# A change to a kernel

A Trainium2 kernel in raw Bass. Each change is traced through the code before it is run; then its result is given, and at the end why.

## The inputs

From the reference program:

~~~python
kernel_name = 'mk_macaron_d1_jaxref_r4_fb0402'
_drawn_inputs = setup_inputs
def setup_inputs(seed: int=0):
    np.random.seed(seed)
    _w = jnp.asarray
    def _L0_attn_setup():
        import jax, jax.numpy as jnp
        import numpy as np
        DIM_EMB = 256
        NUM_HEADS = 16
        DIM_HEAD = DIM_EMB // NUM_HEADS
        key = jax.random.key(seed)
        k1, k2, k3 = jax.random.split(key, 3)
        x = jax.random.normal(k1, (4, 512, DIM_EMB), dtype=jnp.float32)
        w_qkv = jax.random.normal(k2, (3 * NUM_HEADS * DIM_HEAD, DIM_EMB), dtype=jnp.float32) * DIM_EMB ** (-0.5)
        w_out = jax.random.normal(k3, (DIM_EMB, NUM_HEADS * DIM_HEAD), dtype=jnp.float32) * (NUM_HEADS * DIM_HEAD) ** (-0.5)
        return {'x': x, 'w_qkv': w_qkv, 'w_out': w_out}
    _L0_attn_in = _L0_attn_setup()
    def _L0_ffn_setup():
        import jax, jax.numpy as jnp
        import numpy as np
        BLOCK = 16
        _GRID = jnp.array([0.0, 0.5, 1.0, 1.5, 2.0, 3.0, 4.0, 6.0], dtype=jnp.float32)
        _MID = jnp.array([0.25, 0.75, 1.25, 1.75, 2.5, 3.5, 5.0], dtype=jnp.float32)
        def fp4_quant_dequant(x):
            shape = x.shape
            xb = x.reshape(shape[:-1] + (shape[-1] // BLOCK, BLOCK))
            scale = jnp.max(jnp.abs(xb), axis=-1, keepdims=True) / 6.0
            scale = jnp.maximum(scale, jnp.float32(1e-12))
            xn = xb / scale
            idx = jnp.searchsorted(_MID, jnp.abs(xn))
            q = _GRID[idx] * jnp.sign(xn) * scale
            return q.reshape(shape)
        def fp4_linear(x, w):
            xq = fp4_quant_dequant(x)
            wq = fp4_quant_dequant(w)
            return jnp.einsum('bsk,nk->bsn', xq, wq)
        key = jax.random.key(seed)
        k1, k2, k3, k4 = jax.random.split(key, 4)
        H, I = (256, 704)
        x = jax.random.normal(k1, (4, 1024, H), dtype=jnp.float32)
        w_gate = jax.random.normal(k2, (I, H), dtype=jnp.float32) * 0.02
        w_up = jax.random.normal(k3, (I, H), dtype=jnp.float32) * 0.02
        w_down = jax.random.normal(k4, (H, I), dtype=jnp.float32) * 0.02
        return {'x': x, 'w_gate': w_gate, 'w_up': w_up, 'w_down': w_down}
    _L0_ffn_in = _L0_ffn_setup()
    _d = {'L0_attn_x': _L0_attn_in['x'], 'L0_attn_w_qkv': _L0_attn_in['w_qkv'], 'L0_attn_w_out': _L0_attn_in['w_out'], 'L0_ffn_w_gate': _L0_ffn_in['w_gate'], 'L0_ffn_w_up': _L0_ffn_in['w_up'], 'L0_ffn_w_down': _L0_ffn_in['w_down']}
    _x0 = _d['L0_attn_x']
    _d['L0_attn_x'] = jax.random.normal(jax.random.fold_in(jax.random.key(seed), 1), (4, 2048, 256), dtype=_x0.dtype)
    del _x0
    return _d
def setup_inputs(seed=0):
    import zlib
    import numpy as np
    out = dict(_drawn_inputs(seed))
    spreads = {}
    factors = {}
    for name, (base, spread) in spreads.items():
        noise = np.random.default_rng([zlib.crc32(name.encode()), seed]).standard_normal(out[name].shape)
        drawn = base * np.exp(spread * noise) if base else spread * noise
        out[name] = jnp.asarray(drawn.astype(out[name].dtype))
    for name, factor in factors.items():
        out[name] = (out[name] * factor).astype(out[name].dtype)
    return out
~~~

## The kernel

This version passes the check below. Parts that the changes do not touch are left out, as marked.

~~~python
from contextlib import ExitStack
import numpy as np
import concourse.bass as bass
from concourse import mybir
ALU = mybir.AluOpType
ACT = mybir.ActivationFunctionType
AX = mybir.AxisListType
F32 = mybir.dt.float32
BF16 = mybir.dt.bfloat16
I32 = mybir.dt.int32
P = 128
D = 256
I = 704
H = 16
DH = 16
B, S = 4, 2048
KT = S // P
NT = B * KT
KD = D // P
FC = 6
BLK = 16
HW = I // 2
LAST = I - (FC - 1) * P
# ... lines 24 to 26 left out
SHRINK = 1.0 + 2.0**-22
TINY = 1e-12
def blocks_of(ap):
    return ap.rearrange("p (b k) -> p b k", k=BLK)
def spread(scale, width):
    return scale.unsqueeze(2).broadcast_to([P, width // BLK, BLK])
def staged(eng, step, n, back, ahead, unroll=2):
    lo = -(-(back + 2) // unroll) * unroll
    hi = lo + (n - ahead - lo) // unroll * unroll
    for i in range(-ahead, lo):
        step(i, i % unroll, lambda k, i=i: 0 <= i + k < n)
    with eng.Fori(lo, hi - unroll + 1, unroll) as i:
        for u in range(unroll):
            step(i + u, u, lambda k: True)
    for i in range(hi, n + back):
        step(i, i % unroll, lambda k, i=i: 0 <= i + k < n)
# ... lines 43 to 46 left out
PAIRS = 6 * DH
# ... lines 48 to 63 left out
def weights_phase(nc, m, x, w_qkv, w_out, w_gate, w_up, w_down):
    GU = 2 * I // P
    W1, W2 = GU * D, KD * I
    with ExitStack() as ctx:
        def sb(name, shape, dt=F32):
            return ctx.enter_context(nc.sbuf_tensor(name, shape, dt))
        def sem(name):
            return ctx.enter_context(nc.semaphore(name))
        raw = sb("w_raw", [P, W1 + W2])
        gu, dn = raw[:, 0:W1], raw[:, W1:W1 + W2]
        gu3 = gu.rearrange("p (r d) -> p r d", d=D)
        dn3 = dn.rearrange("p (r i) -> p r i", i=I)
        qkv_raw = sb("qkv_raw", [P, 6, D])
        out_raw = sb("out_raw", [P, KD, D])
# ... lines 78 to 81 left out
        ps = ctx.enter_context(nc.psum_tensor("w_ps", [P, 8, 512], F32))
        gate_loaded, ffn_loaded, proj_loaded = sem("gate_w_loaded"), sem("ffn_w_loaded"), sem("proj_w_loaded")
        half = I - (I // P) * P
        full = I // P
        x_loaded = [sem(f"x_loaded{b}") for b in range(B)]
        ident_zero, ident_ready = sem("ident_zero"), sem("ident_ready")
        dve_step = sem("w_dve_step")
        ROUNDERS = 8
        gu_quantised, dn_step = sem("gate_up_quantised"), sem("w_down_step")
        DN_STEPS = 3
        turned, kept = sem("w_turned"), sem("w_kept")
        jobs = []
        for k in range(KD):
# ... lines 95 to 98 left out
            jobs.append(([out_raw[:, j, k * P:(k + 1) * P] for j in range(KD)], m.w_outT[:, k, :], P))
        first_quantised = len(jobs)
        for k in range(KD):
# ... lines 102 to 106 left out
        for c in range(FC):
            rows = P if c < FC - 1 else LAST
            jobs.append(([dn3[:, j, c * P:c * P + rows] for j in range(KD)], m.w_dnT[0:rows, c, :], rows))
        with nc.Block() as block:
            @block.sync
            def _(sp):
                sp.dma_start(gu3[:, 0:full, :], w_gate[0:full * P, :].rearrange("(r p) d -> p r d", p=P)).then_inc(gate_loaded, 16)
                sp.dma_start(gu3[0:half, full, :], w_gate[full * P:I, :]).then_inc(ffn_loaded, 16)
                sp.dma_start(gu3[half:P, full, :], w_up[0:half, :]).then_inc(ffn_loaded, 16)
                sp.dma_start(gu3[:, full + 1:GU, :], w_up[half:I, :].rearrange("(r p) d -> p r d", p=P)).then_inc(ffn_loaded, 16)
# ... lines 117 to 122 left out
            def _(pool):
                nc.gpsimd.memset(m.ident[:], 0.0).then_inc(ident_zero, 1)
                nc.gpsimd.memset(m.ident_bf[:], 0.0).then_inc(ident_zero, 1)
                pool.wait_ge(ident_zero, 2)
                for t in (m.ident, m.ident_bf):
# ... lines 128 to 131 left out
                nc.gpsimd.tensor_tensor(s_dn, s_dn, r_dn, ALU.add).then_inc(dn_step, 1)
# ... lines 133 to 135 left out
                nc.gpsimd.tensor_tensor(blocks_of(dn), blocks_of(s_dn), spread(scale[:, W1 // BLK:], W2), ALU.mult).then_inc(dn_step, 1)
            @block.tensor
            def _(pe):
                pe.wait_ge(ident_ready, 2)
                pe.wait_ge(proj_loaded, 32)
                for j, (pieces, _, rows) in enumerate(jobs):
# ... lines 142 to 147 left out
                    for k, piece in enumerate(pieces):
                        last = nc.tensor.transpose(ps[0:rows, j % 8, k * P:(k + 1) * P], piece, m.ident[:])
                    last.then_inc(turned, 1)
            @block.scalar
            def _(act):
                for j, (pieces, to, rows) in enumerate(jobs):
                    act.wait_ge(turned, j + 1)
                    nc.scalar.copy(to, ps[0:rows, j % 8, 0:len(pieces) * P]).then_inc(kept, 1)
            @block.vector
            def _(dve):
                n = [0]
                def link(ins):
                    n[0] += 1
                    ins.then_inc(dve_step, 1)
# ... lines 162 to 167 stand in the diff
                dve.wait_ge(ffn_loaded, 64)
                link(nc.vector.tensor_reduce(amax[:, W0 // BLK:], blocks_of(raw[:, W0:]), AX.X, ALU.max, apply_absolute_value=True))
                nc.vector.tensor_scalar(scale[:], amax[:], 1.0 / 6.0, TINY, ALU.mult, ALU.max).then_inc(dve_step, 1)
                n[0] += 1
                link(nc.vector.tensor_scalar(inv[:], amax[:], SHRINK / 6.0, TINY, ALU.mult, ALU.max))
                link(nc.vector.reciprocal(inv[:], inv[:]))
                link(nc.vector.tensor_tensor(blocks_of(scaled), blocks_of(raw[:]), spread(inv[:], W), ALU.mult))
                link(nc.vector.tensor_scalar(rounder.bitcast(I32), scaled.bitcast(I32), EXPONENT, None, ALU.bitwise_and))
                link(nc.vector.tensor_scalar(rounder, rounder, 1.0, ROUNDER, ALU.max, ALU.mult))
                link(nc.vector.tensor_tensor(scaled[:, 0:W1], scaled[:, 0:W1], rounder[:, 0:W1], ALU.add))
                link(nc.vector.tensor_tensor(scaled[:, 0:W1], scaled[:, 0:W1], rounder[:, 0:W1], ALU.subtract))
                nc.vector.tensor_tensor(blocks_of(gu), blocks_of(scaled[:, 0:W1]), spread(scale[:, 0:W1 // BLK], W1), ALU.mult).then_inc(gu_quantised, 1)
                for b in range(B):
                    dve.wait_ge(x_loaded[b], 16)
                    for t in range(b * KT, (b + 1) * KT):
                        nc.vector.bn_stats(m.stats[:, t, :], m.x[:, t, :])
def norm_phase(nc, m, tag):
    with ExitStack() as ctx:
        def sb(name):
            return ctx.enter_context(nc.sbuf_tensor(f"{name}_{tag}", [P, NT], F32))
# ... lines 188 to 191 left out
        mean_e, m2_e, mean_o, m2_o = (m.stats[:, :, k] for k in (1, 2, 4, 5))
        with nc.Block() as block:
            @block.vector
            def _(dve):
# ... lines 196 to 200 left out
                link(nc.vector.tensor_tensor(mean[:], mean_e, mean_o, ALU.add))
                link(nc.vector.tensor_scalar(mean[:], mean[:], -0.5, None, ALU.mult))
                link(nc.vector.tensor_tensor(diff[:], mean_e, mean_o, ALU.subtract))
                link(nc.vector.tensor_tensor(diff[:], diff[:], diff[:], ALU.mult))
                link(nc.vector.tensor_tensor(var[:], m2_e, m2_o, ALU.add))
                link(nc.vector.scalar_tensor_tensor(out=var[:], in0=diff[:], scalar=D / 4.0, in1=var[:], op0=ALU.mult, op1=ALU.add))
                link(nc.vector.tensor_scalar(var[:], var[:], 1.0 / D, EPS, ALU.mult, ALU.add))
                dve.wait_ge(rooted, 1)
                link(nc.vector.reciprocal(m.rstd[:], root[:]))
                link(nc.vector.tensor_tensor(corr[:], var[:], m.rstd[:], ALU.mult))
                link(nc.vector.tensor_tensor(corr[:], corr[:], m.rstd[:], ALU.mult))
                link(nc.vector.tensor_scalar(corr[:], corr[:], -0.5, 1.5, ALU.mult, ALU.add))
                link(nc.vector.tensor_tensor(m.rstd[:], m.rstd[:], corr[:], ALU.mult))
                link(nc.vector.tensor_tensor(m.shift[:], mean[:], m.rstd[:], ALU.mult))
# ... lines 215 to 217 left out
                nc.scalar.activation(root[:], var[:], ACT.Sqrt).then_inc(rooted, 1)
def ffn_phase(nc, m, tag, out):
    with ExitStack() as ctx:
        def sb(name, shape, dt=F32):
            return ctx.enter_context(nc.sbuf_tensor(f"{name}_{tag}", shape, dt))
        def sem(name):
            return ctx.enter_context(nc.semaphore(f"{name}_{tag}"))
        def bank(name, shape):
            return ctx.enter_context(nc.psum_tensor(f"{name}_{tag}", shape, F32))
        XB, HB = D // BLK, I // BLK
        z, zs, zq = (sb(n, [P, 2, D]) for n in ("z", "z_scaled", "z_quant"))
        zM, zr = (sb(n, [P, D]) for n in ("z_rounder", "z_rounded"))
        zamax = sb("z_amax", [P, XB])
        zscale, zinv = (sb(n, [P, 2, XB]) for n in ("z_scale", "z_inv"))
# ... lines 232 to 252 stand in the diff
        H_STEPS = 8
        gate = ps_gu[:, 0:2, 0:HW]
# ... lines 255 to 275 stand in the diff
                        nc.scalar.activation(z[:, q, :], m.x[:, i + 4, :], ACT.Identity,
                                             bias=m.shift[:, bass.ds(i + 4, 1)], scale=m.rstd[:, bass.ds(i + 4, 1)]).then_inc(z_ready, 1)
                    if live(0):
                        act.wait_ge(gu_done, i + 1)
# ... lines 280 to 299 stand in the diff
                            dve.wait_ge(pool_z, (i + 2) * PZ_STEPS)
                        nc.vector.tensor_scalar(zscale[:, 1 - q, :], zamax[:], SHRINK / 6.0, TINY, ALU.mult, ALU.max).then_inc(z_step, 1)
                    if z3:
                        dve.wait_ge(z_step, (i + 3) * Z_STEPS + 2)
                        nc.vector.reciprocal(zinv[:, 1 - q, :], zscale[:, 1 - q, :]).then_inc(z_step, 1)
                    if here:
# ... lines 306 to 313 stand in the diff
                    if here:
                        link(2)
                        if live(-2):
                            dve.wait_ge(hq_ready, i - 1)
                        nc.vector.tensor_scalar(hscale[:, q, :], hamax[:], SHRINK / 6.0, TINY, ALU.mult, ALU.max).then_inc(h_step, 1)
                    if here:
                        link(3)
                        nc.vector.reciprocal(hinv[:], hscale[:, q, :]).then_inc(h_step, 1)
                    if here:
                        link(4)
                        nc.vector.tensor_tensor(blocks_of(hs[:, q, :]), blocks_of(h[:]), spread(hinv[:], I), ALU.mult).then_inc(h_step, 1)
                    if z3:
                        dve.wait_ge(z_scaled, i + 4)
                        if live(2):
                            dve.wait_ge(pool_z, (i + 2) * PZ_STEPS + 2)
                        nc.vector.tensor_scalar(zM[:].bitcast(I32), zs[:, 1 - q, :].bitcast(I32), EXPONENT, None, ALU.bitwise_and).then_inc(m_step, 1)
                    if here:
                        link(5)
                        nc.vector.tensor_scalar(hM[:, q, :].bitcast(I32), hs[:, q, :].bitcast(I32), EXPONENT, None, ALU.bitwise_and).then_inc(h_step, 1)
                    if z3:
                        dve.wait_ge(m_step, (i + 3) * M_STEPS + 1)
                        nc.vector.tensor_scalar(zM[:], zM[:], 1.0, ROUNDER, ALU.max, ALU.mult).then_inc(m_step, 1)
                    if here:
                        link(6)
                        nc.vector.tensor_scalar(hM[:, q, :], hM[:, q, :], 1.0, ROUNDER, ALU.max, ALU.mult).then_inc(h_step, 1)
# ... lines 339 to 345 stand in the diff
                    if live(3):
                        pool.wait_ge(z_step, (i + 4) * Z_STEPS)
                        nc.gpsimd.tensor_tensor(blocks_of(zs[:, 1 - q, :]), blocks_of(z[:, 1 - q, :]), spread(zinv[:, 1 - q, :], D), ALU.mult).then_inc(z_scaled, 1)
                        pool.wait_ge(m_step, (i + 4) * M_STEPS)
                        nc.gpsimd.tensor_tensor(zr[:], zs[:, 1 - q, :], zM[:], ALU.add).then_inc(pool_z, 1)
                        pool.wait_ge(pool_z, (i + 3) * PZ_STEPS + 1)
                        nc.gpsimd.tensor_tensor(zr[:], zr[:], zM[:], ALU.subtract).then_inc(pool_z, 1)
                        pool.wait_ge(pool_z, (i + 3) * PZ_STEPS + 2)
                        if live(1):
                            pool.wait_ge(zT_turned, i + 2)
                        nc.gpsimd.tensor_tensor(blocks_of(zq[:, 1 - q, :]), blocks_of(zr[:]), spread(zscale[:, 1 - q, :], D), ALU.mult).then_inc(pool_z, 1)
                    if live(0):
                        pool.wait_ge(h_step, (i + 1) * H_STEPS)
                        if live(-1):
                            pool.wait_ge(hq_ready, i)
                        nc.gpsimd.tensor_tensor(hr[:], hs[:, q, :], hM[:, q, :], ALU.subtract).then_inc(hr_ready, 1)
# ... lines 362 to 375 stand in the diff
                def step(i, q, live):
# ... lines 377 to 389 stand in the diff
                        if live(-1):
                            pe.wait_ge(h_step, (i - 1) * H_STEPS + 1)
                        for k in range(KD):
                            for c in range(4):
                                last = nc.tensor.matmul(ps_gu[:, c, 0:HW], zT[:, q, k * P:(k + 1) * P],
                                                        m.w_guT[:, k, c * HW:(c + 1) * HW], start=(k == 0), stop=(k == KD - 1))
# ... lines 396 to 411 stand in the diff
                    G = 4
                    result = out.rearrange("b (p k) d -> b p k d", k=KT)
                    with sp.Fori(0, B) as b:
                        for j in range(KT // G):
                            sp.wait_ge(x_done, b * KT + (j + 1) * G)
                            sp.dma_start(result[b, :, j * G:(j + 1) * G, :],
                                         m.x[:, bass.ds(b * KT + j * G, G), :]).then_inc(stored, 16)
                    sp.wait_ge(stored, 16 * NT // G)
def project_phase(nc, m):
    C = 4
    NC = NT // C
    W = C * P
    MAX_FROM = NC // 2
    DUOS = 2 * KT // (NC - MAX_FROM)
    with ExitStack() as ctx:
        def sb(name, shape, dt=F32):
            return ctx.enter_context(nc.sbuf_tensor(name, shape, dt))
        def sem(name):
            return ctx.enter_context(nc.semaphore(name))
        y = sb("y", [P, C, D])
        yT = sb("yT", [P, 2, KD, W])
        parts = sb("qk_parts", [P, 2, 3, 4, W], BF16)
        rest = sb("qk_rest", [P, 4, W])
        ps_T = ctx.enter_context(nc.psum_tensor("ps_yT", [P, KD, W], F32))
        ps_qk = ctx.enter_context(nc.psum_tensor("ps_qk", [P, 4, W], F32))
        ps_v = ctx.enter_context(nc.psum_tensor("ps_v", [P, C, D], F32))
        y_ready, y_turned, yT_kept = sem("y_ready"), sem("y_turned"), sem("yT_kept")
        qk_done, v_done, v_kept = sem("qk_done"), sem("v_done"), sem("v_kept")
        high, rested, middle, low = sem("high_part"), sem("rest_ready"), sem("middle_part"), sem("low_part")
        parts_stored = [sem("parts_stored0"), sem("parts_stored1")]
        STORES = 6
        duo_full, duo_used = sem("duo_full"), sem("duo_used")
        def chunks(eng, step):
            for i in range(-2, C):
                step(i, i % 2, lambda k, i=i: 0 <= i + k < NC, False)
            for lo, hi, maxima in ((C, MAX_FROM, False), (MAX_FROM, NC - 2, True)):
                with eng.Fori(lo, hi - 1, 2) as i:
                    for u in range(2):
                        step(i + u, u, lambda k: True, maxima)
            for i in range(NC - 2, NC + 2):
                step(i, i % 2, lambda k, i=i: 0 <= i + k < NC, i < NC)
        with nc.Block() as block:
            @block.scalar
            def _(act):
                def step(i, q, live, maxima):
                    if live(1):
                        act.wait_ge(y_turned, i + 2)
                        if live(-1):
                            act.wait_ge(v_done, i)
                        nc.scalar.copy(yT[:, 1 - q], ps_T[:]).then_inc(yT_kept, 1)
                    if live(-1):
                        act.wait_ge(rested, i)
                        nc.scalar.copy(parts[:, 1 - q, 1], rest[:]).then_inc(middle, 1)
                    if live(2):
                        if live(1):
                            act.wait_ge(y_turned, i + 2)
                        for j in range(C):
                            t = (i + 2) * C + j
                            last = nc.scalar.activation(y[:, j, :], m.x[:, t, :], ACT.Identity,
                                                        bias=m.shift[:, bass.ds(t, 1)], scale=m.rstd[:, bass.ds(t, 1)])
                        last.then_inc(y_ready, 1)
                    if live(0):
                        act.wait_ge(qk_done, i + 1)
                        if live(-2):
                            act.wait_ge(parts_stored[q], (i // 2) * (16 * STORES) if isinstance(i, int) else (i - q) * (8 * STORES))
                        nc.scalar.copy(parts[:, q, 0], ps_qk[:]).then_inc(high, 1)
                chunks(act, step)
            @block.tensor
            def _(pe):
                def duo(i, r, live):
# ... lines 482 to 487 left out
                    for e in range(2):
                        kb = 2 * (r % 2) + e
                        last = nc.tensor.matmul(ps_T[:, e, :], m.Q0[0:PAIRS, bass.ds((i - MAX_FROM) * (DUOS // 2 * P) + r // 2 * P, P)],
                                                m.K0[0:PAIRS, kb * W:(kb + 1) * W], start=True, stop=True)
                    last.then_inc(duo_full, 1)
                def step(i, q, live, maxima):
                    if live(1):
                        pe.wait_ge(y_ready, i + 2)
                        if live(0):
                            pe.wait_ge(yT_kept, i + 1)
                        for j in range(C):
                            for k in range(KD):
                                last = nc.tensor.transpose(ps_T[:, k, j * P:(j + 1) * P], y[:, j, k * P:(k + 1) * P], m.ident[:])
                        last.then_inc(y_turned, 1)
                    if live(0):
                        pe.wait_ge(yT_kept, i + 1)
                        if live(-1):
                            pe.wait_ge(rested, i)
                        for f in range(4):
                            for k in range(KD):
                                last = nc.tensor.matmul(ps_qk[:, f, :], m.w_qkvT[:, k, f * P:(f + 1) * P], yT[:, q, k, :],
                                                        start=(k == 0), stop=(k == KD - 1))
                            if f == 3:
                                last.then_inc(qk_done, 1)
                            if maxima:
                                duo(i, f, live)
                        if live(-1):
                            pe.wait_ge(v_kept, i)
                        for j in range(C):
                            for k in range(KD):
                                last = nc.tensor.matmul(ps_v[:, j, :], yT[:, q, k, j * P:(j + 1) * P], m.w_qkvT[:, k, 2 * D:3 * D],
                                                        start=(k == 0), stop=(k == KD - 1))
                        last.then_inc(v_done, 1)
                        if maxima:
                            pe.wait_ge(duo_used, (i - MAX_FROM) * DUOS + DUOS)
                chunks(pe, step)
            @block.vector
            def _(dve):
                v_at = m.va.rearrange("p (b h k d) -> p b k h d", b=B, h=H, d=DH)
                def body(b, maxima):
                    for cc in range(NC // B):
                        if maxima:
                            for r in range(DUOS):
# ... lines 531 to 533 left out
                                nc.vector.tensor_reduce(at, ps_T[:], AX.X, ALU.max).then_inc(duo_used, 1)
# ... lines 535 to 539 left out
                        for j in range(C):
                            last = nc.vector.tensor_copy(v_at[:, b, cc * C + j], ps_v[:, j].rearrange("p (h d) -> p h d", d=DH))
                        last.then_inc(v_kept, 1)
# ... lines 543 to 553 left out
            def _(sp):
                def store(b):
                    for cc in range(NC // B):
                        sp.wait_ge(low, b * (NC // B) + cc + 1)
                        for s in range(2):
                            for part in range(3):
                                rows = m.qk_parts[s, part].rearrange("(b f p) t -> b p f t", b=B, p=P)
                                sp.dma_start(rows[b, :, :, cc * W:(cc + 1) * W],
# ... lines 562 to 570 left out
def attend_phase(nc, m):
# ... lines 572 to 576 left out
    STRIP = 32
# ... lines 578 to 583 left out
    with ExitStack() as ctx:
        def sb(name, shape, dt=F32):
            return ctx.enter_context(nc.sbuf_tensor(name, shape, dt))
        def sem(name):
            return ctx.enter_context(nc.semaphore(name))
        Q = [m.Q0] + [sb(f"Q{s}", [ROWS, S], BF16) for s in range(1, SLOTS)]
        K = [m.K0] + [sb(f"K{s}", [ROWS, S], BF16) for s in range(1, SLOTS)]
        V = [sb(f"V{s}", [P, KT, 32]) for s in range(SLOTS)]
        probs = sb("probs", [P, 4, HALF])
        OT = sb("OT", [P, 512])
# ... lines 594 to 599 left out
        ps_s = ctx.enter_context(nc.psum_tensor("ps_s", [P, 2, HALF], F32))
        ps_o = ctx.enter_context(nc.psum_tensor("ps_o", [P, 512], F32))
        ps_b = ctx.enter_context(nc.psum_tensor("ps_b", [P, RING, 512], F32))
        qk_loaded = [m.qk_loaded0] + [sem(f"qk_loaded{s}") for s in range(1, SLOTS)]
        v_ready, ones_set = sem("v_ready"), sem("ones_set")
        bank_full, bank_free = sem("bank_full"), sem("bank_free")
        neg_ready, neg_step, neg_loaded = sem("neg_ready"), sem("neg_step"), sem("neg_loaded")
        scored, exped, pv_done = sem("scored"), sem("exped"), sem("pv_done")
        o_kept, inv_done, rows_set = sem("o_kept"), sem("inv_done"), sem("rows_of_ones_set")
# ... lines 609 to 636 left out
        with nc.Block() as block:
# ... lines 638 to 689 left out
            def _(act):
                def keep_o(g):
# ... lines 692 to 694 left out
                    nc.scalar.copy(OT[:], ps_o[:]).then_inc(o_kept, 1)
# ... lines 696 to 707 left out
            def _(dve):
                def unit(ring, s, k):
                    n, bank = ring.next()
                    dve.wait_ge(bank_full, n + 1)
                    nc.vector.tensor_reduce(mx[:, s, k // 4, bass.ds(k % 4, 1)], ps_b[:, bank, :], AX.X, ALU.max).then_inc(bank_free, 1)
# ... lines 713 to 716 left out
                def keep_neg(ring, n):
                    at, bank = ring.next()
# ... lines 719 to 721 left out
                    nc.vector.tensor_copy(neg_T[:], ps_b[0:3 * KT, bank].bitcast(BF16)[:, 0:P]).then_inc(bank_free, 1)
                def normalise(ring, g):
                    at, bank = ring.next()
# ... lines 725 to 730 left out
                    nc.vector.tensor_tensor(to[:, g - 1], o[:, :, :, 0:DH],
                                            denom[:].unsqueeze(3).broadcast_to([P, 4, 4, DH]), ALU.mult).then_inc(bank_free, 1)
# ... lines 733 to 757 left out
            def _(pe):
                def take(ring):
                    n, bank = ring.next()
# ... lines 761 to 763 left out
                def unit(ring, n, s, k):
# ... lines 765 to 769 left out
                    bank = take(ring)
                    for j in range(0, P, STRIP):
                        last = nc.tensor.matmul(ps_b[j:j + STRIP, bank, :], Q[s][0:PAIRS, qt * P + j:qt * P + j + STRIP],
                                                K[s][0:PAIRS, kb * 512:(kb + 1) * 512], start=True, stop=True)
                    last.then_inc(bank_full, 1)
                def turn_neg(ring, n):
                    pe.wait_ge(neg_step, (n + 1) * NEG_STEPS)
                    bank = take(ring)
                    nc.tensor.transpose(ps_b[:, bank].bitcast(BF16)[:, 0:P], neg_padded[:], m.ident_bf[:]).then_inc(bank_full, 1)
                def turn_o(ring, g):
                    pe.wait_ge(o_kept, g)
                    bank = take(ring)
                    for j in range(4):
                        last = nc.tensor.transpose(ps_b[:, bank, j * P:(j + 1) * P], OT[:, j * P:(j + 1) * P], m.ident[:])
                    last.then_inc(bank_full, 1)
                def values(g, s, kt):
# ... lines 786 to 790 left out
                    for c in range(4):
                        last = nc.tensor.matmul(ps_o[32 * c:32 * c + 32, :], V[s][:, kt, :],
                                                probs[:, (2 * kt + c // 2) % 4, (c % 2) * 512:(c % 2 + 1) * 512],
                                                start=(kt == 0), stop=(kt == KT - 1))
                    last.then_inc(pv_done, 1)
                def body(g, s):
# ... lines 797 to 799 left out
                    for kt in range(KT):
                        for maxima, c in ORDER:
# ... lines 802 to 811 left out
                            for j in range(0, P, STRIP):
                                last = nc.tensor.matmul(ps_s[j:j + STRIP, half, (c % 2) * 512:(c % 2 + 1) * 512],
                                                        K[s][:, kt * P + j:kt * P + j + STRIP],
                                                        Q[s][:, c * 512:(c + 1) * 512], start=True, stop=True)
                            if c % 2:
                                last.then_inc(scored, 1)
# ... lines 818 to 834 left out
def merge_phase(nc, m):
    G = 4
    NG = NT // G
    with ExitStack() as ctx:
        def sb(name, shape, dt=F32):
            return ctx.enter_context(nc.sbuf_tensor(name, shape, dt))
        def sem(name):
            return ctx.enter_context(nc.semaphore(name))
        a = sb("a", [P, 2, G, H, DH])
        aT = sb("aT", [P, 2, G * KD, P])
        ps_T = ctx.enter_context(nc.psum_tensor("ps_aT", [P, 2, G * KD, P], F32))
        ps_y = ctx.enter_context(nc.psum_tensor("ps_y", [P, 2, G, D], F32))
        a_ready, a_turned, aT_kept = sem("a_ready"), sem("a_turned"), sem("aT_kept")
        y_done, x_done = sem("y_done"), sem("x2_done")
        with nc.Block() as block:
            @block.gpsimd
            def _(pool):
                heads = m.va.rearrange("p (b h k d) -> p b k h d", b=B, h=H, d=DH)
                def body(b):
                    for j in range(NG // B):
# ... lines 855 to 857 left out
                        for t in range(G):
                            last = nc.gpsimd.tensor_copy(a[:, j % 2, t], heads[:, b, j * G + t])
                        last.then_inc(a_ready, 1)
                batches(pool, body)
            @block.tensor
            def _(pe):
                def step(i, q, live):
                    if live(1):
                        pe.wait_ge(a_ready, i + 2)
                        if live(-1):
                            pe.wait_ge(aT_kept, i)
                        for t in range(G):
                            flat = a[:, 1 - q, t].rearrange("p h d -> p (h d)")
                            for k in range(KD):
                                last = nc.tensor.transpose(ps_T[:, 1 - q, t * KD + k, :], flat[:, k * P:(k + 1) * P], m.ident[:])
                        last.then_inc(a_turned, 1)
                    if live(0):
                        pe.wait_ge(aT_kept, i + 1)
                        if live(-2):
                            pe.wait_ge(x_done, i - 1)
                        for t in range(G):
                            for k in range(KD):
                                last = nc.tensor.matmul(ps_y[:, q, t, :], aT[:, q, t * KD + k, :], m.w_outT[:, k, :],
                                                        start=(k == 0), stop=(k == KD - 1))
                        last.then_inc(y_done, 1)
                staged(pe, step, NG, 2, 1)
            @block.scalar
            def _(act):
                def step(i, q, live):
                    if live(0):
                        act.wait_ge(a_turned, i + 1)
                        if live(-2):
                            act.wait_ge(y_done, i - 1)
                        nc.scalar.copy(aT[:, q], ps_T[:, q]).then_inc(aT_kept, 1)
                staged(act, step, NG, 2, 0)
            @block.vector
            def _(dve):
                def step(i, q, live):
                    if live(0):
                        dve.wait_ge(y_done, i + 1)
                        tiles = m.x[:, bass.ds(i * G, G), :]
                        nc.vector.tensor_tensor(tiles, ps_y[:, q], tiles, ALU.add).then_inc(x_done, 1)
                        dve.wait_ge(x_done, i + 1)
                        for t in range(G):
                            nc.vector.bn_stats(m.stats[:, i * G + t, :], m.x[:, i * G + t, :])
                staged(dve, step, NG, 2, 0)
def program(nc, x, w_qkv, w_out, w_gate, w_up, w_down, out, qk_parts):
    with ExitStack() as ctx:
        def sb(name, shape, dt=F32):
            return ctx.enter_context(nc.sbuf_tensor(name, shape, dt))
# ... lines 908 to 911 left out
        m.w_dnT = sb("w_dnT", [P, FC, D])
        m.w_qkvT = sb("w_qkvT", [P, KD, 3 * D])
        m.w_outT = sb("w_outT", [P, KD, D])
        m.ident = sb("ident", [P, P])
        m.ident_bf = sb("ident_bf", [P, P], BF16)
        m.stats = sb("stats", [P, NT, 6])
# ... lines 918 to 924 left out
        with ExitStack() as heads_only:
            m.Q0, m.K0 = (heads_only.enter_context(nc.sbuf_tensor(n, [ROWS, S], BF16)) for n in ("Q0", "K0"))
# ... lines 927 to 933 left out
def kernel(**inputs):
# ... lines 935 to 943 left out
    qk_parts = nc.dram_tensor("qk_parts_dram", (2, 3, B * H * DH, S), BF16, kind="Internal").ap()
# ... lines 945 to 947 left out
~~~

## The check

Each version is built for the chip and then run in the instruction-level simulator with its race detector on. The run must end, and the outputs must be finite and agree with the reference within bounds. A version can fail by a data race, a semaphore race, a deadlock, NaN or inf, wrong values, a read of memory that it has not written, or a refusal by the build. The simulator fills memory that was never written with NaN and refuses most reads of bytes that still belong to an earlier tile.

## Change 1, to the kernel above

~~~diff
--- before.py
+++ after.py
@@ -162,6 +162,7 @@
                     dve.wait_ge(dve_step, n[0])
                 W = W1 + W2
                 W0 = full * D
+                nc.vector.memset(m.w_dnT[LAST:P, FC - 1, :], 0.0)
                 dve.wait_ge(gate_loaded, 16)
                 nc.vector.tensor_reduce(amax[:, 0:W0 // BLK], blocks_of(raw[:, 0:W0]), AX.X, ALU.max, apply_absolute_value=True).then_inc(dve_step, 1)
                 n[0] += 1
@@ -232,21 +233,23 @@
         zT = sb("zT", [P, 2, KD * P])
         silu = sb("silu", [P, I])
         h, hr = (sb(n, [P, I]) for n in ("h", "h_rounded"))
-        hs, hM, hq = (sb(n, [P, 2, I]) for n in ("h_scaled", "h_rounder", "h_quant"))
+        hs, hM = (sb(n, [P, 2, I]) for n in ("h_scaled", "h_rounder"))
+        hq = sb("h_quant", [P, 2, FC * P])
         hamax, hinv = (sb(n, [P, HB]) for n in ("h_amax", "h_inv"))
         hscale = sb("h_scale", [P, 2, HB])
         hT = sb("hT", [P, 2, FC * P])
         ps_gu = bank("ps_gu", [P, 4, 512])
-        ps_zT = bank("ps_zT", [P, 512])
-        ps_hT = bank("ps_hT", [P, 1024])
-        ps_dn = bank("ps_dn", [P, 512])
+        ps_T = bank("ps_T", [P, 1024])
+        ps_hT, ps_zT = ps_T[:, 0:FC * P], ps_T[:, FC * P:]
+        ps_dn = bank("ps_dn", [P, 2, 512])
         z_ready, z_step, z_scaled = sem("z_ready"), sem("z_step"), sem("z_scaled_ready")
         m_step, pool_z = sem("m_step"), sem("pool_z_step")
         zT_turned, zT_kept = sem("zT_turned"), sem("zT_kept")
         gu_done, silu_done, h_step, hr_ready, hq_ready = (sem(n) for n in ("gu_done", "silu_done", "h_step", "hr_ready", "hq_ready"))
         hT_turned, hT_kept, dn_done, x_done = sem("hT_turned"), sem("hT_kept"), sem("dn_done"), sem("x_done")
         stats_done = sem("stats_done")
-        stored = sem("stored")
+        stored, pad_set = sem("stored"), sem("pad_set")
+        AHEAD, LAG = 4, 3
         Z_STEPS = 3
         M_STEPS = 2
         PZ_STEPS = 3
@@ -255,21 +258,25 @@
         up = ps_gu[:, 2:4, 0:HW]
         def halves(ap):
             return ap.rearrange("p (a i) -> p a i", a=2)
+        def straight(step):
+            for i in range(-AHEAD, NT + LAG + 1):
+                step(i, i % 2, lambda k, i=i: 0 <= i + k < NT)
         with nc.Block() as block:
             @block.scalar
             def _(act):
                 def step(i, q, live):
                     if live(1):
                         act.wait_ge(zT_turned, i + 2)
+                        if live(-LAG):
+                            act.wait_ge(hT_turned, i - LAG + 1)
                         if live(-1):
                             act.wait_ge(gu_done, i)
-                        nc.scalar.copy(zT[:, 1 - q, :], ps_zT[:, 0:KD * P]).then_inc(zT_kept, 1)
-                    if live(-2):
-                        act.wait_ge(hT_turned, i - 1)
-                        if live(-4):
-                            act.wait_ge(dn_done, i - 3)
-                        nc.scalar.copy(hT[:, q, 0:(FC - 1) * P], ps_hT[:, 0:(FC - 1) * P])
-                        nc.scalar.copy(hT[0:LAST, q, (FC - 1) * P:], ps_hT[0:LAST, (FC - 1) * P:FC * P]).then_inc(hT_kept, 1)
+                        nc.scalar.copy(zT[:, 1 - q, :], ps_zT).then_inc(zT_kept, 1)
+                    if live(-LAG):
+                        act.wait_ge(hT_turned, i - LAG + 1)
+                        if live(-LAG - 2):
+                            act.wait_ge(dn_done, i - LAG - 1)
+                        nc.scalar.copy(hT[:, 1 - q, :], ps_hT[:, 0:FC * P]).then_inc(hT_kept, 1)
                     if live(4):
                         if live(2):
                             act.wait_ge(z_scaled, i + 3)
@@ -280,20 +287,20 @@
                         if live(-1):
                             act.wait_ge(h_step, (i - 1) * H_STEPS + 1)
                         nc.scalar.activation(halves(silu[:]), gate, ACT.Silu, scale=1.0 / SHRINK).then_inc(silu_done, 1)
-                staged(act, step, NT, 4, 4)
+                straight(step)
             @block.vector
             def _(dve):
                 def step(i, q, live):
-                    here, z3, old = live(0), live(3), live(-3)
+                    here, z3, old = live(0), live(3), live(-LAG - 1)
                     def link(k):
                         dve.wait_ge(h_step, i * H_STEPS + k)
                     if z3:
                         dve.wait_ge(z_ready, i + 4)
                         nc.vector.tensor_reduce(zamax[:], blocks_of(z[:, 1 - q, :]), AX.X, ALU.max, apply_absolute_value=True).then_inc(z_step, 1)
                     if old:
-                        dve.wait_ge(dn_done, i - 2)
-                        nc.vector.scalar_tensor_tensor(out=m.x[:, i - 3, :], in0=ps_dn[:, 0:D], scalar=0.5 / SHRINK**2,
-                                                       in1=m.x[:, i - 3, :], op0=ALU.mult, op1=ALU.add).then_inc(x_done, 1)
+                        dve.wait_ge(dn_done, i - LAG)
+                        nc.vector.scalar_tensor_tensor(out=m.x[:, i - LAG - 1, :], in0=ps_dn[:, q, 0:D], scalar=0.5 / SHRINK**2,
+                                                       in1=m.x[:, i - LAG - 1, :], op0=ALU.mult, op1=ALU.add).then_inc(x_done, 1)
                     if z3:
                         dve.wait_ge(z_step, (i + 3) * Z_STEPS + 1)
                         if live(1):
@@ -306,8 +313,8 @@
                         dve.wait_ge(silu_done, i + 1)
                         nc.vector.tensor_tensor(halves(h[:]), up, halves(silu[:]), ALU.mult).then_inc(h_step, 1)
                     if old and out is None:
-                        dve.wait_ge(x_done, i - 2)
-                        nc.vector.bn_stats(m.stats[:, i - 3, :], m.x[:, i - 3, :])
+                        dve.wait_ge(x_done, i - LAG)
+                        nc.vector.bn_stats(m.stats[:, i - LAG - 1, :], m.x[:, i - LAG - 1, :])
                     if here:
                         link(1)
                         nc.vector.tensor_reduce(hamax[:], blocks_of(h[:]), AX.X, ALU.max, apply_absolute_value=True).then_inc(h_step, 1)
@@ -339,7 +346,7 @@
                     if here:
                         link(7)
                         nc.vector.tensor_tensor(hs[:, q, :], hs[:, q, :], hM[:, q, :], ALU.add).then_inc(h_step, 1)
-                staged(dve, step, NT, 4, 4)
+                straight(step)
             @block.gpsimd
             def _(pool):
                 def step(i, q, live):
@@ -362,14 +369,17 @@
                         pool.wait_ge(hr_ready, i + 1)
                         if live(-2):
                             pool.wait_ge(hT_turned, i - 1)
-                        nc.gpsimd.tensor_tensor(blocks_of(hq[:, q, :]), blocks_of(hr[:]), spread(hscale[:, q, :], I), ALU.mult).then_inc(hq_ready, 1)
-                staged(pool, step, NT, 4, 4)
+                        nc.gpsimd.tensor_tensor(blocks_of(hq[:, q, 0:I]), blocks_of(hr[:]), spread(hscale[:, q, :], I), ALU.mult).then_inc(hq_ready, 1)
+                nc.gpsimd.memset(hq[:, :, I:], 0.0).then_inc(pad_set, 1)
+                straight(step)
             @block.tensor
             def _(pe):
                 def turn_z(i, q, live):
                     pe.wait_ge(pool_z, (i + 2) * PZ_STEPS)
                     if live(0):
                         pe.wait_ge(zT_kept, i + 1)
+                    if live(-LAG - 1):
+                        pe.wait_ge(hT_kept, i - LAG)
                     for k in range(KD):
                         last = nc.tensor.transpose(ps_zT[:, k * P:(k + 1) * P], zq[:, 1 - q, k * P:(k + 1) * P], m.ident[:])
                     last.then_inc(zT_turned, 1)
@@ -377,13 +387,12 @@
                     first = isinstance(i, int) and i == 0
                     if live(1) and not first:
                         turn_z(i, q, live)
-                    if live(-2):
-                        pe.wait_ge(hq_ready, i - 1)
-                        if live(-3):
-                            pe.wait_ge(hT_kept, i - 2)
+                    if live(-LAG):
+                        pe.wait_ge(hq_ready, i - LAG + 1)
+                        if live(-LAG - 1):
+                            pe.wait_ge(hT_kept, i - LAG)
                         for c in range(FC):
-                            rows = P if c < FC - 1 else LAST
-                            last = nc.tensor.transpose(ps_hT[0:rows, c * P:(c + 1) * P], hq[:, q, c * P:c * P + rows], m.ident[:])
+                            last = nc.tensor.transpose(ps_hT[:, c * P:(c + 1) * P], hq[:, 1 - q, c * P:(c + 1) * P], m.ident[:])
                         last.then_inc(hT_turned, 1)
                     if live(0):
                         pe.wait_ge(zT_kept, i + 1)
@@ -396,16 +405,16 @@
                         last.then_inc(gu_done, 1)
                     if first:
                         turn_z(i, q, live)
-                    if live(-2):
-                        pe.wait_ge(hT_kept, i - 1)
-                        if live(-3):
-                            pe.wait_ge(x_done, i - 2)
+                    if live(-LAG):
+                        pe.wait_ge(hT_kept, i - LAG + 1)
+                        if live(-LAG - 2):
+                            pe.wait_ge(x_done, i - LAG - 1)
                         for c in range(FC):
-                            rows = P if c < FC - 1 else LAST
-                            last = nc.tensor.matmul(ps_dn[:, 0:D], hT[0:rows, q, c * P:(c + 1) * P], m.w_dnT[0:rows, c, :],
+                            last = nc.tensor.matmul(ps_dn[:, 1 - q, 0:D], hT[:, 1 - q, c * P:(c + 1) * P], m.w_dnT[:, c, :],
                                                     start=(c == 0), stop=(c == FC - 1))
                         last.then_inc(dn_done, 1)
-                staged(pe, step, NT, 4, 4)
+                pe.wait_ge(pad_set, 1)
+                straight(step)
             if out is not None:
                 @block.sync
                 def _(sp):
~~~

### Trace

1. The diff, in order.
 - `weights_phase`: a vector memset of `m.w_dnT[LAST:P, FC - 1, :]`, partitions 64..127 of chunk 5.
 - `hq` goes from [P, 2, 704] to [P, 2, 768]. `ps_zT` and `ps_hT` become slices of `ps_T` [P, 1024]. `ps_dn` becomes [P, 2, 512]. `pad_set`, `AHEAD = 4`, `LAG = 3` and `straight` are new.
 - Scalar: a new `hT_turned` wait before the `zT` copy; the `hT` copy moves from tile i-2 to tile i-3 and takes all 768 columns.
 - Vector: the residual update and `bn_stats` move from tile i-3 to i-4, reading `ps_dn[:, q]`.
 - Pool: writes `hq[:, q, 0:I]`, and memsets the pad.
 - Tensor: `turn_z` gains an `hT_kept` wait; `hT` transposes and the down matmuls move to tile i-3, with 128 rows in every chunk.
 - All four engines use `straight` instead of `staged`.

2. The weight pad. LAST = 704 - 640 = 64, so the memset covers partitions 64..127. The transposed job for c = 5 writes `m.w_dnT[0:rows, c, :]` with rows = 64, so the two writes share no partition. The memset has no increment. Its reader is the PE matmul in `ffn_phase`, behind the end of the weights `nc.Block()`. The last `bn_stats` of the same stream has no increment either, and its result is also read in a later block; the phase boundary orders both. The operand starts on a quadrant boundary and is plain fp32 SBUF. The next vector instructions touch `raw` and `amax` only. Closed.

3. The `hq` pad. `nc.gpsimd.memset(hq[:, :, I:], 0.0).then_inc(pad_set, 1)` zeroes columns 704..767 of both slots. Later Pool writes end at column 704, so nothing overwrites it. PE does `pe.wait_ge(pad_set, 1)` before its first step. One increment, one waiter, value 1. The transpose of chunk 5 reads columns 640..767: 64 written by the quantiser and 64 zeros. The output is 128 finite rows, and rows 64..127 meet zero weights. No NaN arises from 0 * 0.

4. PSUM space. `ps_gu` 4 banks, `ps_T` 2 banks, `ps_dn` 2 banks: 8 in all, as before (4+1+2+1). `ps_hT` is columns 0..767 and `ps_zT` columns 768..1023. Transpose outputs are 128 columns each and start at multiples of 128, so none crosses column 512. The down output is 256 columns inside one bank. SBUF grows by 512 bytes per partition; the total cannot be formed because program-level allocations are left out.

5. Shared bank: columns 512..1023 hold both hT chunks 4,5 and zT. Can PE write the bank while ACT reads it? The Trainium skill's PSUM page says a TensorE write and a ScalarE read in one bank and quadrant collide even at disjoint columns.
 - ACT reading zT, step 10 (tile 11): it waits `zT_turned` 12 and `hT_turned` 8, that is tile 7, the tile PE turns in step 10. All PE writes of step 10 to this bank are done. PE's next write is `turn_z` in step 11, which waits `zT_kept` 12, satisfied by this very copy, and `hT_kept` 8, tile 7, the copy that follows it.
 - Step 2: ACT has no `hT_turned` wait, and PE has no hT work until step 3. Step 3 begins with `turn_z`, waiting `zT_kept` 4, which is ACT's step 2 copy.
 - Step 0: `turn_z` runs after the gate/up matmuls; ACT waits `zT_turned` 2. No hT work.

6. The tail of that bank. At PE step 63 `live(1)` is false, so `turn_z` and its wait on `zT_kept` vanish. The hT transposes of tile 60 wait `hq_ready` 61 and `hT_kept` 60. Could ACT still be reading zT of tile 63? That copy is in ACT step 62, issued before the hT copy of tile 59, which gives `hT_kept` 60. The skill's PSUM page calls ScalarE's queue strict FIFO, and the hT copy's completion follows the earlier copy on that engine. Both also read the same bank through one engine, so the second cannot finish before the first has been through it. Steps 64..66 wait `hT_kept` 61..63 in turn. No overlap remains.

7. Does a transpose in the shared bank damage the neighbour's data? The skill says a first matmul clears bits over the bank, not data. hT transposes clear zT's bits, yet zT is complete and nothing accumulates onto it. The earlier kernel already had four independent transposes in a bank.

8. `hT` and `ps_dn` slots. PE step i handles tile i-3, slot 1-q by parity. ACT step 10 writes `hT[:, 0...]`: 1-q = 1, tile 7, slot 1. The former tenant is tile 5; ACT waits `dn_done` i-4 = 6, which is tile 5. PE writes `ps_dn[:, 1]` for tile 7 after `x_done` 6, tile 5. The matmul waits `hT_kept` 8, tile 7. Vector step 10 reads `ps_dn[:, 0]`, tile 6, after `dn_done` 7. The tensor and vector engines are then in different banks. First trips: step 3 does tile 0 without reuse waits; step 5 is the first with `live(-5)`, waiting `x_done` 1 and `dn_done` 1, correct.

9. `hq` slots. Pool step 10 writes tile 10, slot 0, after `hT_turned` 9, tile 8. PE reads tile 8 in step 11 from slot 1 - 1 = 0. Correct data and reuse.

10. Is there a cycle, now that Pool step i needs PE step i+1? PE step 11 up to the hT transposes needs `pool_z` 39 (tile 12, Pool step 9), `zT_kept` 12 (ACT step 10), `hT_kept` 8 (ACT step 10), `hq_ready` 9 (Pool step 8). None needs Pool step 10's final write. ACT step 10 reaches both copies before its `z_scaled` wait; they need PE step 10's transposes and `gu_done` 10. ACT step 9's earlier `z_scaled` 12 is tile 11, Pool step 8, whose z part precedes its `hq` write. PE step 10 must finish first: its gate/up needs `h_step` 73 from vector step 9, and its down matmul needs ACT step 10's hT copy and `x_done` 6 from vector step 9. Vector step 9 waits `dn_done` 6 (PE step 8) and `hq_ready` 8 (tile 7, Pool step 7), which waits `hT_turned` 6, tile 5, PE step 8. Every edge goes back.

11. ACT step 10 waits `hT_turned` 8 before the zT copy: PE turns tile 7 in step 10 before its gate/up matmuls, with zT of tile 10 kept in ACT step 9. No cycle. At step 0, gate/up of tile 0 needs `zT_kept` 1 from ACT step -1, which waits `zT_turned` 1 from PE step -1. It starts.

12. Ends. `straight` runs -4..67. The last residual is tile 67-4 = 63 at step 67. The down matmul of tile 63 is at step 66. x tile 0 is activated at step -4. `x_done` reaches 64, and sync's last wait is 3*16+16 = 64. `bn_stats` of tile i-4 waits `x_done` i-3, the matching count. Integer indices are accepted by `bass.ds(i + 4, 1)` as in the former prologue.

13. Nothing found fails. The riskiest new access is ACT's read of `ps_zT` in a bank that PE also writes with hT; `act.wait_ge(hT_turned, i - LAG + 1)` and the new `hT_kept` wait in `turn_z` close it, and step 63 closes through `hT_kept` 60. The unformed SBUF sum leaves small doubt. The forecast is a pass.

Verdict before the run: it passes the check (chance of passing: 88 in 100).

### Result

The version passed the check. It also gave the right result on a Trainium2 chip.

## Why change 1 passed

A near version failed with a data race:

~~~text
PsumBankConflict: PSUM bank conflict (core 0): DVE READ(ps_dn_f1) and the earlier PE WRITE(ps_dn_f1) both use PSUM bank 7, partitions 0-31, and nothing orders them: the earlier instruction is PE instruction #126 and engine DVE is only synchronized with PE instructions through #104.
Prior Instruction I-4209 :  PE Matmult out=[dt.float32@ps_dn_f1_set+256:[[512, 128], [1, 256]]] in=[dt.float32@w_dnT_set+1280:[[1536, 128], [1, 256]], dt.float32@hT_f1_set+1408:[[1536, 128], [1, 128]]] start_tensor_calc=False stop_tensor_calc=True tile_size=(128, 128) tile_position=(0, 0)  update:S[dn_done_f1]++1
[cut]
~~~

From that version to this one:

~~~diff
--- before.py
+++ after.py
@@ -240,7 +240,7 @@
         hT = sb("hT", [P, 2, FC * P])
         ps_gu = bank("ps_gu", [P, 4, 512])
-        ps_zT = bank("ps_zT", [P, 512])
-        ps_hT = bank("ps_hT", [P, 1024])
-        ps_dn = bank("ps_dn", [P, 2, D])
+        ps_T = bank("ps_T", [P, 1024])
+        ps_hT, ps_zT = ps_T[:, 0:FC * P], ps_T[:, FC * P:]
+        ps_dn = bank("ps_dn", [P, 2, 512])
         z_ready, z_step, z_scaled = sem("z_ready"), sem("z_step"), sem("z_scaled_ready")
         m_step, pool_z = sem("m_step"), sem("pool_z_step")
@@ -268,7 +268,9 @@
                     if live(1):
                         act.wait_ge(zT_turned, i + 2)
+                        if live(-LAG):
+                            act.wait_ge(hT_turned, i - LAG + 1)
                         if live(-1):
                             act.wait_ge(gu_done, i)
-                        nc.scalar.copy(zT[:, 1 - q, :], ps_zT[:, 0:KD * P]).then_inc(zT_kept, 1)
+                        nc.scalar.copy(zT[:, 1 - q, :], ps_zT).then_inc(zT_kept, 1)
                     if live(-LAG):
                         act.wait_ge(hT_turned, i - LAG + 1)
@@ -298,5 +300,5 @@
                     if old:
                         dve.wait_ge(dn_done, i - LAG)
-                        nc.vector.scalar_tensor_tensor(out=m.x[:, i - LAG - 1, :], in0=ps_dn[:, q, :], scalar=0.5 / SHRINK**2,
+                        nc.vector.scalar_tensor_tensor(out=m.x[:, i - LAG - 1, :], in0=ps_dn[:, q, 0:D], scalar=0.5 / SHRINK**2,
                                                        in1=m.x[:, i - LAG - 1, :], op0=ALU.mult, op1=ALU.add).then_inc(x_done, 1)
                     if z3:
@@ -377,4 +379,6 @@
                     if live(0):
                         pe.wait_ge(zT_kept, i + 1)
+                    if live(-LAG - 1):
+                        pe.wait_ge(hT_kept, i - LAG)
                     for k in range(KD):
                         last = nc.tensor.transpose(ps_zT[:, k * P:(k + 1) * P], zq[:, 1 - q, k * P:(k + 1) * P], m.ident[:])
@@ -407,5 +411,5 @@
                             pe.wait_ge(x_done, i - LAG - 1)
                         for c in range(FC):
-                            last = nc.tensor.matmul(ps_dn[:, 1 - q, :], hT[:, 1 - q, c * P:(c + 1) * P], m.w_dnT[:, c, :],
+                            last = nc.tensor.matmul(ps_dn[:, 1 - q, 0:D], hT[:, 1 - q, c * P:(c + 1) * P], m.w_dnT[:, c, :],
                                                     start=(c == 0), stop=(c == FC - 1))
                         last.then_inc(dn_done, 1)
~~~

The easiest place to break is `ps_dn`. In step i, PE writes tile i-3 into slot `1 - q` while DVE reads tile i-4 from slot `q`. DVE's wait `dn_done, i - LAG` covers only its own tile, so PE's next group is unordered against that read.

`ps_dn = bank("ps_dn", [P, 2, 512])` makes each slot 2048 bytes, one bank. The near version's `[P, 2, D]` puts both 1024-byte slots in one. Its message names a DVE read of `ps_dn_f1` against a PE write at `ps_dn_f1_set+256`, slot 1, with `w_dnT_set+1280`, the last chunk. Both use bank 7. The DVE slot is not printed; likely it is slot 0.

The deciding rule, in the message and the Trainium skill's PSUM page, is that two engines must be kept apart by bank and quadrant, disjoint columns included.

Before the widening the banks were 4 + 1 + 2 + 1 = 8. The extra one comes from placing `ps_zT` behind `ps_hT` in `ps_T`. That sharing is covered by the `hT_turned` wait before the `zT` copy and the `hT_kept` wait in `turn_z`. The near version lacks those two waits, but there the two tiles lie in separate banks; no run of the merged tile without them is shown.

The trace in hindsight. The forecast was right. Step 8 decided it: tile 7 is written in slot 1 while tile 6 is read from slot 0, "in different banks". Steps 5 and 6 close the second risk, the shared `ps_T` bank, including step 63, where `turn_z` is gone.

Step 8 has one false quote: ACT step 10 "writes `hT[:, 0...]`". The line writes `hT[:, 1 - q, :]`, which is slot 1.

Step 2 relied on ordering at the phase boundary, whose surrounding lines are left out, and step 4 could form no SBUF total. The build and the passing check settle both for the simulator, and the chip's right result agrees.

To carry over. When a PSUM tile is split into slots so that one engine fills one while another drains the other, compute the bytes per slot: distinct slots inside one 2 KiB bank still conflict. When the bank for this is gained by merging two other tiles, check the waits between every writer and reader of the merged bank, the final trips included.
